# A change to a kernel

A Trainium2 kernel in Tile for eight cores. Each change is traced through the code before it is run; then its result is given, and at the end why.

## The inputs

From the reference program:

~~~python
kernel_name = 'mk_decoder_postln_d1_seqx_r4_3c1b0a'
~~~

The reference program's inputs, by name, type and shape, before any split over the cores:

~~~text
x: bfloat16 [16, 256, 256]
ctx_1024: bfloat16 [16, 256, 256]
L0_attn_Wq: bfloat16 [256, 256]
L0_attn_bq: bfloat16 [256]
L0_attn_Wk: bfloat16 [256, 256]
L0_attn_bk: bfloat16 [256]
L0_attn_Wv: bfloat16 [256, 256]
L0_attn_bv: bfloat16 [256]
L0_attn_Wo: bfloat16 [256, 256]
L0_attn_bo: bfloat16 [256]
L0_xattn_in_proj_w: bfloat16 [768, 256]
L0_xattn_in_proj_b: bfloat16 [768]
L0_xattn_out_proj_w: bfloat16 [256, 256]
L0_xattn_out_proj_b: bfloat16 [256]
L0_ffn_router_weight: bfloat16 [32, 256]
L0_ffn_router_bias: bfloat16 [32]
L0_ffn_gate_w: bfloat16 [32, 128, 256]
L0_ffn_up_w: bfloat16 [32, 128, 256]
L0_ffn_down_w: bfloat16 [32, 256, 128]
L0_ffn_shared_gate_w: bfloat16 [256, 256]
L0_ffn_shared_up_w: bfloat16 [256, 256]
L0_ffn_shared_down_w: bfloat16 [256, 256]
~~~

## The kernel

This version passes the check below.

~~~python
import concourse.bass as bass
import concourse.tile as tile
from concourse import mybir
BF = mybir.dt.bfloat16
HF = mybir.dt.float16
F32 = mybir.dt.float32
U32 = mybir.dt.uint32
A = mybir.AluOpType
AF = mybir.ActivationFunctionType
AX = mybir.AxisListType
EPS = 1e-5
ALWAYS = 12
STEPS = [12, 16, 20]
SIZES = [4, 4, 12]
LAG = 3
def input_shard_spec():
    s = (("core_a", "core_b", "hbm"), None, None)
    return {"x": s, "ctx_1024": s}
def kernel(tc, ins, outs):
    nc = tc.nc
    out = outs[0]
    mm = nc.tensor.matmul
    W = {k: ins["L0_" + k] for k in (
        "attn_Wq", "attn_bq", "attn_Wk", "attn_bk", "attn_Wv", "attn_bv", "attn_Wo", "attn_bo",
        "xattn_in_proj_w", "xattn_in_proj_b", "xattn_out_proj_w", "xattn_out_proj_b",
        "ffn_router_weight", "ffn_router_bias", "ffn_gate_w", "ffn_up_w", "ffn_down_w",
        "ffn_shared_gate_w", "ffn_shared_up_w", "ffn_shared_down_w")}
    with tc.sbuf_pool(name="const", bufs=1) as cp, \
         tc.sbuf_pool(name="work", bufs=2) as wp, \
         tc.psum_pool(name="ps", bufs=6) as pp, \
         tc.psum_pool(name="acc", bufs=1) as ap_:
        def T(shape, dt=BF, name=None):
            return cp.tile(shape, dt, name=name, tag=name)
        def PS(shape, dt=F32):
            return pp.tile(shape, dt, name="ps", tag="ps")
        xf = ins["x"][:, :, :].rearrange("b s d -> (b s) d")
        cf = ins["ctx_1024"][:, :, :].rearrange("b s d -> (b s) d")
        xT = T([128, 2, 512], name="xT")
        nc.sync.dma_start_transpose(xT[:], xf)
        wq = T([128, 2, 256], name="wq")
        wk = T([128, 2, 256], name="wk")
        wv = T([128, 2, 256], name="wv")
        bqc = T([128, 2], name="bqc")
        bkc = T([128, 2], name="bkc")
        bvc = T([128, 2], name="bvc")
        for t, k in ((wq, "attn_Wq"), (wk, "attn_Wk"), (wv, "attn_Wv")):
            nc.scalar.dma_start(out=t[:], in_=W[k][:, :].rearrange("(k p) d -> p k d", p=128))
        with nc.allow_non_contiguous_dma(reason="bias columns"):
            for t, k in ((bqc, "attn_bq"), (bkc, "attn_bk"), (bvc, "attn_bv")):
                nc.gpsimd.dma_start(out=t[:], in_=W[k][:].rearrange("(k p) -> p k", p=128))
        xn = T([128, 4, 256], name="xn")
        nc.gpsimd.dma_start(out=xn[:], in_=xf.rearrange("(t p) d -> p t d", p=128))
        bo_bc = T([128, 256], name="bo_bc")
        nc.gpsimd.dma_start(out=bo_bc[:], in_=W["attn_bo"][:].partition_broadcast(128))
        box_bc = T([128, 256], name="box_bc")
        nc.gpsimd.dma_start(out=box_bc[:], in_=W["xattn_out_proj_b"][:].partition_broadcast(128))
        rb_bc = T([128, 32], name="rb_bc")
        nc.gpsimd.dma_start(out=rb_bc[:], in_=W["ffn_router_bias"][:].partition_broadcast(128))
        bx = T([128, 6], name="bx")
        with nc.allow_non_contiguous_dma(reason="bias columns"):
            nc.gpsimd.dma_start(out=bx[:], in_=W["xattn_in_proj_b"][:].rearrange("(k p) -> p k", p=128))
        ctxT = T([128, 2, 512], name="ctxT")
        nc.sync.dma_start_transpose(ctxT[:], cf)
        wxT = T([128, 2, 768], name="wxT")
        nc.sync.dma_start_transpose(wxT[:], W["xattn_in_proj_w"][:, :])
        woT = T([128, 2, 256], name="woT")
        nc.sync.dma_start_transpose(woT[:], W["attn_Wo"][:, :])
        woxT = T([128, 2, 256], name="woxT")
        nc.sync.dma_start_transpose(woxT[:], W["xattn_out_proj_w"][:, :])
        ctxD = T([128, 2, 8, 2, 64], name="ctxD")
        for k in range(2):
            for h in range(2):
                nc.sync.dma_start(out=ctxD[:, k, :, h, :], in_=ctxT[:, k, :].rearrange("p (c q) -> p c q", c=8))
        rwT = T([128, 2, 32], name="rwT")
        nc.sync.dma_start_transpose(rwT[:], W["ffn_router_weight"][:, :])
        gT = T([128, 2, 34 * 128], name="gT")
        uT = T([128, 2, 34 * 128], name="uT")
        dT = T([128, 34, 256], name="dT")
        gw = W["ffn_gate_w"][:, :, :].rearrange("e i h -> (e i) h")
        uw = W["ffn_up_w"][:, :, :].rearrange("e i h -> (e i) h")
        dw = W["ffn_down_w"][:, :, :].rearrange("e h i -> (e h) i")
        nc.sync.dma_start_transpose(gT[:, :, 32 * 128:], W["ffn_shared_gate_w"][:, :])
        nc.sync.dma_start_transpose(uT[:, :, 32 * 128:], W["ffn_shared_up_w"][:, :])
        nc.sync.dma_start_transpose(dT[:, 32:34, :], W["ffn_shared_down_w"][:, :])
        for c in range(8):
            s = slice(c * 512, (c + 1) * 512)
            nc.sync.dma_start_transpose(gT[:, :, s], gw[s, :])
            nc.sync.dma_start_transpose(uT[:, :, s], uw[s, :])
            nc.sync.dma_start_transpose(dT[:, c * 4:(c + 1) * 4, :].rearrange("p e h -> p (e h)").unsqueeze(1), dw[c * 1024:(c + 1) * 1024, :])
        warm = T([128, 256], name="warm")
        nc.vector.memset(warm[:], 0.0)
        ident = T([128, 128], name="ident")
        nc.gpsimd.memset(ident[:], 1.0)
        nc.gpsimd.affine_select(out=ident[:], in_=ident[:], pattern=[[-1, 128]], compare_op=A.is_equal, fill=0.0, base=0, channel_multiplier=1)
        identh = T([128, 128], HF, name="identh")
        nc.gpsimd.tensor_copy(identh[:], ident[:])
        maskc = T([128, 8], F32, name="maskc")
        nc.vector.memset(maskc[:], 1.0)
        nc.gpsimd.affine_select(out=maskc[:], in_=maskc[:], pattern=[[-16, 8]], compare_op=A.is_ge, fill=0.0, base=0, channel_multiplier=1)
        nc.gpsimd.affine_select(out=maskc[:], in_=maskc[:], pattern=[[16, 8]], compare_op=A.is_ge, fill=0.0, base=15, channel_multiplier=-1)
        selh = T([128, 16, 64], name="selh")
        nc.gpsimd.memset(selh[:], 1.0)
        nc.gpsimd.affine_select(out=selh[:], in_=selh[:], pattern=[[-1, 16], [0, 64]], compare_op=A.is_equal, fill=0.0, base=0, channel_multiplier=1)
        half = T([128, 4], F32, name="half")
        nc.gpsimd.memset(half[:], -0.5)
        iota32 = T([128, 128], F32, name="iota32")
        nc.gpsimd.iota(iota32[:], pattern=[[1, 128]], base=0, channel_multiplier=0, allow_small_or_imprecise_dtypes=True)
        vbd = T([128, 8, 8, 34], name="vbd")
        nc.vector.memset(vbd[:], 0.0)
        nc.vector.memset(vbd[0:64, :, :, 16:17], 1.0)
        nc.vector.memset(vbd[64:128, :, :, 33:34], 1.0)
        revi = T([128, 32], F32, name="revi")
        nc.gpsimd.iota(revi[:], pattern=[[-1, 32]], base=31, channel_multiplier=0, allow_small_or_imprecise_dtypes=True)
        revc = T([128, 1], F32, name="revc")
        nc.gpsimd.iota(revc[:], pattern=[[0, 1]], base=31, channel_multiplier=-1, allow_small_or_imprecise_dtypes=True)
        ecol = T([128, 1], name="ecol")
        nc.vector.memset(ecol[:], 0.0)
        nc.gpsimd.iota(ecol[0:32, :], pattern=[[0, 1]], base=0, channel_multiplier=128, allow_small_or_imprecise_dtypes=True)
        onec = T([128, 128], name="onec")
        nc.vector.memset(onec[:], 1.0)
        negm = T([128, 4, 128], HF, name="negm")
        nc.vector.memset(negm[:], 0.0)
        wt = [T([128, 2, 128], name=f"wt{b}") for b in range(2)]
        mskb = [T([128, 2, 128], name=f"mskb{b}") for b in range(2)]
        tmpx = [T([128, 2, 36], F32, name=f"tmpx{b}") for b in range(2)]
        t8s = [T([128, 2, 8], F32, name=f"t8s{b}") for b in range(2)]
        gsx = [T([128, 2, 8], F32, name=f"gsx{b}") for b in range(2)]
        for b in range(2):
            nc.vector.memset(wt[b][:], 0.0)
            nc.vector.memset(mskb[b][:], 0.0)
            nc.vector.memset(tmpx[b][:], -1e30)
            nc.vector.memset(t8s[b][:], -1e30)
            nc.vector.memset(gsx[b][:], -1e30)
        onef = T([128, 64], F32, name="onef")
        nc.vector.memset(onef[:], 1.0)
        bxf = T([128, 6], F32, name="bxf")
        qb = T([128, 2], F32, name="qb")
        m_sb = T([128, 2, 256], HF, name="m_sb")
        c_sb = T([128, 2], F32, name="c_sb")
        wr = T([128, 2], HF, name="wr")
        rb1 = T([128, 4], F32, name="rb1")
        rbh = T([128, 4], F32, name="rbh")
        rbn = T([128, 4], F32, name="rbn")
        aT = T([128, 2, 512], HF, name="aT")
        g_sb = T([128, 2, 256], HF, name="g_sb")
        bvo = T([128, 256], F32, name="bvo")
        bvx = T([128, 256], F32, name="bvx")
        vw = T([128, 4, 256], HF, name="vw")
        xb = T([128, 4, 256], F32, name="xb")
        kT = T([128, 2, 512], name="kT")
        kbd = [T([128, 8, 8, 64], name=f"kbd{g}") for g in range(2)]
        x1 = T([128, 4, 256], F32, name="x1")
        x1b = T([128, 4, 256], HF, name="x1b")
        x1T = T([128, 2, 512], HF, name="x1T")
        x2b = T([128, 4, 256], HF, name="x2b")
        x2T = T([128, 2, 512], HF, name="x2T")
        qT = T([128, 2, 512], HF, name="qT")
        negmT = T([128, 512], HF, name="negmT")
        pX = T([128, 8, 512], HF, name="pX")
        oT = T([128, 2, 512], HF, name="oT")
        acc = [ap_.tile([128, 2, 256], F32, name=f"accps{b}") for b in range(2)]
        wtT = T([128, 512], name="wtT")
        perm = [T([128, 128], name=f"perm{b}") for b in range(2)]
        wps = [T([32, 256], name=f"wps{b}") for b in range(2)]
        wpd = [nc.dram_tensor(f"wpd{b}", [32, 256], BF, kind="Internal") for b in range(2)]
        steps_ = T([128, 8], F32, name="steps_")
        for i, v in enumerate(STEPS):
            nc.vector.memset(steps_[:, i:i + 1], v + 0.5)
        sizes_ = T([128, 8], F32, name="sizes_")
        for i, v in enumerate(SIZES):
            nc.vector.memset(sizes_[:, i:i + 1], float(v))
        ordi = [T([1, 36], mybir.dt.int32, name=f"ordi{b}") for b in range(2)]
        def wbc(b, p, n=1):
            if b == 0:
                v = kbd[p // 16][:].rearrange("p c h k -> p (c h k)")
                s = p % 16
            elif p < 16:
                v = pX[:].rearrange("p h t -> p (h t)").bitcast(BF)
                s = p
            else:
                v = (xb if p < 24 else x1)[:].rearrange("p t d -> p (t d)").bitcast(BF)
                s = p % 8
            return v.rearrange("p (e t) -> p e t", t=256)[:, s:s + n, :]
        def fill(n, keep=False):
            for _ in range(n):
                mm(acc[1][:, 0, :], lhsT=warm[:, 0:128], rhs=warm[:], start=not keep, stop=not keep, skip_group_check=True)
        def weights_self():
            pm = PS([128, 2, 256])
            for m in range(2):
                for k in range(2):
                    mm(pm[:, m, :], lhsT=wq[:, k, m * 128:(m + 1) * 128], rhs=wk[:, k, :], start=k == 0, stop=k == 1)
            nc.vector.tensor_copy(m_sb[:, 0, :], pm[:, 0, :])
            nc.scalar.copy(m_sb[:, 1, :], pm[:, 1, :])
            c_ps = PS([128, 8])
            for j, (wa, bc) in enumerate(((wk, bqc), (wq, bkc))):
                for m in range(2):
                    for k in range(2):
                        mm(c_ps[:, 2 * j + m:2 * j + m + 1], lhsT=wa[:, k, m * 128:(m + 1) * 128], rhs=bc[:, k:k + 1], start=k == 0, stop=k == 1)
            nc.vector.tensor_copy(c_sb[:], c_ps[:, 0:2])
            nc.vector.tensor_copy(wr[:], c_ps[:, 2:4])
            r_ps = PS([128, 4])
            for t in range(4):
                for k in range(2):
                    mm(r_ps[:, t:t + 1], lhsT=bqc[:, k:k + 1].to_broadcast([128, 128]), rhs=bkc[:, k:k + 1], start=k == 0, stop=False)
                for k in range(2):
                    mm(r_ps[:, t:t + 1], lhsT=xT[:, k, t * 128:(t + 1) * 128], rhs=wr[:, k:k + 1], start=False, stop=k == 1)
            nc.vector.tensor_copy(rb1[:], r_ps[:])
            nc.vector.tensor_scalar(rbh[:], r_ps[:], 0.5, None, A.mult)
            nc.vector.tensor_scalar(rbn[:], r_ps[:], -1.0, None, A.mult)
            for m in range(2):
                ps = PS([128, 512])
                for k in range(2):
                    mm(ps[:], lhsT=m_sb[:, k, m * 128:(m + 1) * 128], rhs=xT[:, k, :], start=k == 0, stop=k == 1)
                if m == 0:
                    nc.vector.tensor_scalar(aT[:, m, :], ps[:], c_sb[:, m:m + 1], None, A.add)
                else:
                    nc.scalar.activation(aT[:, m, :], ps[:], AF.Identity, bias=c_sb[:, m:m + 1])
        def weights_vw():
            pg = PS([128, 2, 256])
            for m in range(2):
                for k in range(2):
                    mm(pg[:, m, :], lhsT=wv[:, k, m * 128:(m + 1) * 128], rhs=woT[:, k, :], start=k == 0, stop=k == 1)
            nc.scalar.copy(g_sb[:], pg[:])
            ps = PS([128, 256])
            for k in range(2):
                mm(ps[:], lhsT=bvc[:, k:k + 1].to_broadcast([128, 128]), rhs=woT[:, k, :], start=k == 0, stop=k == 1)
            nc.vector.tensor_tensor(bvo[:], ps[:], bo_bc[:], A.add)
            nc.gpsimd.tensor_tensor(xb[:], xn[:], bvo[:].unsqueeze(1).to_broadcast([128, 4, 256]), A.add)
        def values_vw(b):
            ps = PS([128, 2, 256])
            for i in range(2):
                t = 2 * b + i
                for k in range(2):
                    mm(ps[:, i, :], lhsT=xT[:, k, t * 128:(t + 1) * 128], rhs=g_sb[:, k, :], start=k == 0, stop=k == 1)
            nc.scalar.copy(vw[:, 2 * b:2 * b + 2, :], ps[:])
        def keys(g):
            if g == 0:
                nc.vector.tensor_copy(bxf[:], bx[:])
                nc.vector.tensor_scalar(qb[:], bx[:, 0:2], 0.25, None, A.mult)
            ps = PS([128, 512])
            for k in range(2):
                mm(ps[:], lhsT=wxT[:, k, 256 + g * 128:256 + (g + 1) * 128], rhs=ctxT[:, k, :], start=k == 0, stop=k == 1)
            nc.scalar.activation(kT[:, g, :], ps[:], AF.Identity, bias=bxf[:, 2 + g:3 + g])
        def keys_bd(g, hs, act=False):
            for h in hs:
                o, i_, m_ = kbd[g][:, :, h, :], kT[:, g, :].rearrange("p (c q) -> p c q", c=8), maskc[:, h:h + 1]
                if act:
                    nc.scalar.activation(o, i_, AF.Copy, scale=m_)
                else:
                    nc.vector.tensor_scalar(o, i_, m_, None, A.mult)
        def bias_x():
            ps = PS([128, 256])
            for k in range(2):
                mm(ps[:], lhsT=bx[:, 4 + k:5 + k].to_broadcast([128, 128]), rhs=woxT[:, k, :], start=k == 0, stop=k == 1)
            nc.vector.tensor_tensor(bvx[:], ps[:], box_bc[:], A.add)
        def values_bd(c2):
            ps = PS([128, 2, 256])
            for j in range(2):
                c = c2 * 2 + j
                for k in range(2):
                    mm(ps[:, j, :], lhsT=ctxD[:, k, c, :, :].rearrange("p a b -> p (a b)"), rhs=wxT[:, k, 512:768], start=k == 0, stop=k == 1)
            for h in range(2):
                nc.scalar.copy(vbd[h * 64:(h + 1) * 64, c2 * 2:c2 * 2 + 2, :, h * 17:h * 17 + 16],
                    ps[h * 64:(h + 1) * 64, :, :].rearrange("p c (a h d) -> p c a h d", a=8, h=2)[:, :, :, h, :])
        def ln_stats(res, keep):
            st = wp.tile([128, 2, 6], F32, name="st", tag="st")
            mv = wp.tile([128, 2, 2], F32, name="mv", tag="mv", bufs=4)
            ve = wp.tile([128, 2], F32, name="ve", tag="ve")
            rs = wp.tile([128, 2], F32, name="rs", tag="rs", bufs=4)
            for i in range(2):
                nc.vector.bn_stats(st[:, i, :], res[:, i, :])
            for i in range(2):
                nc.vector.bn_aggr(mv[:, i, :], st[:, i, :])
            nc.vector.tensor_scalar(ve[:], mv[:, :, 1], EPS, None, A.add)
            nc.gpsimd.tensor_tensor(rs[:], ve[:], half[:, 0:2], A.pow)
            keep += [mv, rs]
        def to_T(dst, src, b):
            pst = PS([128, 2, 256], HF)
            for i in range(2):
                for k in range(2):
                    nc.tensor.transpose(pst[:, k, i * 128:(i + 1) * 128], src[:, 2 * b + i, k * 128:(k + 1) * 128], identh[:])
            nc.scalar.copy(dst[:, :, b * 256:(b + 1) * 256], pst[:])
        def batch(b):
            bs = slice(b * 256, (b + 1) * 256)
            z = PS([128, 2, 256])
            for i in range(2):
                t = 2 * b + i
                for k in range(2):
                    mm(z[:, i, :], lhsT=aT[:, k, t * 128:(t + 1) * 128], rhs=xT[:, k, bs], start=k == 0, stop=k == 1)
            yield "S"
            th1 = wp.tile([128, 2, 256], HF, name="th1", tag="th1")
            th2 = wp.tile([128, 2, 256], HF, name="th2", tag="th2")
            for i in range(2):
                nc.scalar.activation(th1[:, i, :], z[:, i, :], AF.Tanh, bias=rbh[:, 2 * b + i:2 * b + i + 1], scale=0.5)
            for i in range(2):
                nc.scalar.activation(th2[:, i, :], z[:, i, :], AF.Tanh, bias=rb1[:, 2 * b + i:2 * b + i + 1])
            tt = wp.tile([128, 2, 256], F32, name="tt", tag="tt")
            for i in range(2):
                nc.vector.scalar_tensor_tensor(tt[:, i, :], z[:, i, :], rbn[:, 2 * b + i:2 * b + i + 1], th1[:, i, :], A.max, A.add)
            yield "theta"
            nc.vector.scalar_tensor_tensor(tt[:], th2[:], 1.5, tt[:], A.mult, A.add)
            nm = wp.tile([128, 2], F32, name="nm", tag="nm")
            nc.vector.tensor_reduce(nm[:], tt[:], AX.X, A.max, negate=True)
            nm2 = wp.tile([128, 2], F32, name="nm2", tag="nm2")
            nc.vector.tensor_scalar(nm2[:], nm[:], 0.1, None, A.mult)
            p_sb = wp.tile([128, 2, 256], HF, name="p_sb", tag="p_sb")
            sm = wp.tile([128, 2], F32, name="sm", tag="sm")
            for i in range(2):
                nc.scalar.activation(p_sb[:, i, :], tt[:, i, :], AF.Exp, bias=nm2[:, i:i + 1], scale=0.1, accum_out=sm[:, i:i + 1])
            yield "exp"
            rc = wp.tile([128, 2], F32, name="rc", tag="rc")
            pst = PS([128, 2, 256], HF)
            for i in range(2):
                for j in range(2):
                    nc.tensor.transpose(pst[:, j, i * 128:(i + 1) * 128], p_sb[:, i, j * 128:(j + 1) * 128], identh[:])
            pT = wp.tile([128, 2, 256], HF, name="pT", tag="pT")
            nc.vector.tensor_copy(pT[:], pst[:])
            yield "pT"
            nc.vector.reciprocal(rc[:], sm[:])
            res = wp.tile([128, 2, 256], F32, name="res", tag="res")
            ps = PS([128, 2, 256])
            for i in range(2):
                for j in range(2):
                    mm(ps[:, i, :], lhsT=pT[:, j, i * 128:(i + 1) * 128], rhs=vw[:, 2 * b + j, :], start=j == 0, stop=j == 1)
            for i in range(2):
                nc.vector.scalar_tensor_tensor(res[:, i, :], ps[:, i, :], rc[:, i:i + 1], xb[:, 2 * b + i, :], A.mult, A.add)
            l1 = []
            ln_stats(res, l1)
            mv, rs = l1
            yield "ln1"
            nb = wp.tile([128, 1], F32, name="nb", tag="nb")
            nc.vector.scalar_tensor_tensor(nb[:], mv[:, 1, 0:1], -1.0, rs[:, 1:2], A.mult, A.mult)
            nc.vector.tensor_scalar(x1b[:, 2 * b, :], res[:, 0, :], mv[:, 0, 0:1], rs[:, 0:1], A.subtract, A.mult)
            nc.scalar.activation(x1b[:, 2 * b + 1, :], res[:, 1, :], AF.Identity, bias=nb[:], scale=rs[:, 1:2])
            to_T(x1T, x1b, b)
            yield "x1T"
            for i in range(2):
                nc.gpsimd.tensor_scalar(x1[:, 2 * b + i, :], res[:, i, :], mv[:, i, 0:1], rs[:, i:i + 1], A.subtract, A.mult)
            ps = PS([128, 2, 256])
            for g in range(2):
                for k in range(2):
                    mm(ps[:, g, :], lhsT=wxT[:, k, g * 128:(g + 1) * 128], rhs=x1T[:, k, bs], start=k == 0, stop=k == 1)
            for g in range(2):
                nc.scalar.activation(qT[:, g, bs], ps[:, g, :], AF.Identity, bias=qb[:, g:g + 1], scale=0.25)
            yield "q"
            for i in range(2):
                t = 2 * b + i
                for g in range(2):
                    ps = PS([128, 512])
                    for j in range(2):
                        c = 2 * t + j
                        mm(ps[j * 64:(j + 1) * 64, :], lhsT=qT[:, g, c * 64:(c + 1) * 64], rhs=kbd[g][:, c, :, :].rearrange("p h k -> p (h k)"), start=True, stop=True)
                    nc.vector.tensor_reduce(negm[:, t, g * 8:(g + 1) * 8], ps[:].rearrange("p (h k) -> p h k", h=8), AX.X, A.max, negate=True)
                if i == 0:
                    yield "max0"
            yield "max"
            pst = PS([128, 2, 128], HF)
            for i in range(2):
                nc.tensor.transpose(pst[:, i, :], negm[:, 2 * b + i, :], identh[:])
            nc.vector.tensor_copy(negmT[:, bs], pst[:].rearrange("p a b -> p (a b)"))
            nc.gpsimd.tensor_tensor(x1[:, 2 * b:2 * b + 2, :], x1[:, 2 * b:2 * b + 2, :], bvx[:].unsqueeze(1).to_broadcast([128, 2, 256]), A.add)
            yield "negmT"
            for hp2 in range(4):
                ps = PS([128, 2, 256])
                for a in range(2):
                    hp = 2 * hp2 + a
                    g, hh = hp // 4, hp % 4
                    for j in range(4):
                        c = 4 * b + j
                        mm(ps[:, a, j * 64:(j + 1) * 64], lhsT=kbd[g][:, c, 2 * hh:2 * hh + 2, :].rearrange("p h k -> p (h k)"), rhs=qT[:, g, c * 64:(c + 1) * 64], start=a == 0 and j == 0, stop=False, skip_group_check=True)
                for a in range(2):
                    hp = 2 * hp2 + a
                    mm(ps[:, a, :], lhsT=selh[:, 2 * hp:2 * hp + 2, :].rearrange("p h k -> p (h k)"), rhs=negmT[:, bs], start=False, stop=True, skip_group_check=True)
                nc.scalar.activation(pX[:, 2 * hp2:2 * hp2 + 2, bs], ps[:], AF.Exp)
                if hp2 == 1:
                    yield "pX0"
            yield "pX"
            o_sb = wp.tile([128, 2, 8, 2, 16], HF, name="o_sb", tag="o_sb")
            for i in range(2):
                t = 2 * b + i
                ps = PS([128, 8, 34])
                for j in range(2):
                    c = 2 * t + j
                    for hp in range(8):
                        mm(ps[j * 64:(j + 1) * 64, hp, :], lhsT=pX[:, hp, c * 64:(c + 1) * 64], rhs=vbd[:, c, hp, :], start=True, stop=True)
                p5 = ps[:].rearrange("p a (h d) -> p a h d", h=2)
                rcx = wp.tile([128, 8, 2], F32, name="rcx", tag="rcx")
                nc.vector.reciprocal(rcx[:].unsqueeze(3), p5[:, :, :, 16:17])
                nc.vector.tensor_tensor(o_sb[:, i], p5[:, :, :, 0:16], rcx[:].unsqueeze(3).to_broadcast([128, 8, 2, 16]), A.mult)
            yield "o"
            pst = PS([128, 2, 256], HF)
            for i in range(2):
                of = o_sb[:, i].rearrange("p a h d -> p (a h d)")
                for k in range(2):
                    nc.tensor.transpose(pst[:, k, i * 128:(i + 1) * 128], of[:, k * 128:(k + 1) * 128], identh[:])
            nc.scalar.copy(oT[:, :, bs], pst[:])
            yield "oT"
            ps = PS([128, 2, 256])
            for i in range(2):
                t = 2 * b + i
                for k in range(2):
                    mm(ps[:, i, :], lhsT=oT[:, k, t * 128:(t + 1) * 128], rhs=woxT[:, k, :], start=k == 0, stop=k == 1)
            res2 = wp.tile([128, 2, 256], F32, name="res2", tag="res2")
            nc.vector.tensor_tensor(res2[:], ps[:], x1[:, 2 * b:2 * b + 2, :], A.add)
            l2 = []
            ln_stats(res2, l2)
            mv, rs = l2
            yield "ln2"
            nb = wp.tile([128, 1], F32, name="nb", tag="nb")
            nc.vector.scalar_tensor_tensor(nb[:], mv[:, 1, 0:1], -1.0, rs[:, 1:2], A.mult, A.mult)
            nc.vector.tensor_scalar(x2b[:, 2 * b, :], res2[:, 0, :], mv[:, 0, 0:1], rs[:, 0:1], A.subtract, A.mult)
            nc.scalar.activation(x2b[:, 2 * b + 1, :], res2[:, 1, :], AF.Identity, bias=nb[:], scale=rs[:, 1:2])
            to_T(x2T, x2b, b)
            yield "x2T"
            ps = PS([128, 2, 32])
            for i in range(2):
                t = 2 * b + i
                for k in range(2):
                    mm(ps[:, i, :], lhsT=x2T[:, k, t * 128:(t + 1) * 128], rhs=rwT[:, k, :], start=k == 0, stop=k == 1)
            sc = wp.tile([128, 2, 32], F32, name="sc", tag="sc")
            nc.scalar.activation(sc[:], ps[:], AF.Exp, scale=-1.0)
            nc.vector.tensor_scalar(sc[:], sc[:], 1.0, None, A.add)
            nc.vector.reciprocal(sc[:], sc[:])
            sfc = wp.tile([128, 2, 32], F32, name="sfc", tag="sfc")
            nc.vector.tensor_tensor(sfc[:], sc[:], rb_bc[:].unsqueeze(1).to_broadcast([128, 2, 32]), A.add)
            yield "scores"
            m8 = wp.tile([128, 2, 4, 8], F32, name="m8", tag="m8")
            for i in range(2):
                for g in range(4):
                    nc.vector.max(m8[:, i, g, :], sfc[:, i, g * 8:(g + 1) * 8])
            yield ""
            gs = gsx[b]
            nc.vector.tensor_tensor(gs[:, :, 0:4], m8[:, :, :, 0], m8[:, :, :, 1], A.add)
            yield ""
            g8 = wp.tile([128, 2, 8], F32, name="g8", tag="g8")
            for i in range(2):
                nc.vector.max(g8[:, i, :], gs[:, i, :])
            yield ""
            tmp = tmpx[b]
            for i in range(2):
                nc.vector.scalar_tensor_tensor(tmp[:, i, 0:32].rearrange("p (g e) -> p g e", g=4), gs[:, i, 0:4].unsqueeze(2).to_broadcast([128, 4, 8]), g8[:, i, 1:2], sfc[:, i, :].rearrange("p (g e) -> p g e", g=4), A.is_ge, A.mult)
            yield ""
            t8 = wp.tile([128, 2, 8], F32, name="t8", tag="t8")
            for i in range(2):
                nc.vector.max(t8[:, i, :], tmp[:, i, 0:32])
            yield ""
            nc.vector.tensor_copy(t8s[b][:, :, 0:4], t8[:, :, 0:4])
            yield ""
            tr = wp.tile([128, 2, 36], F32, name="tr", tag="tr")
            for i in range(2):
                nc.vector.match_replace(tr[:, i, :], t8s[b][:, i, :], tmp[:, i, :], 1e30)
            yield ""
            nc.vector.tensor_scalar(mskb[b][:, :, 0:32], tr[:, :, 0:32], 1e30, None, A.is_ge)
            yield ""
            cp_ = PS([128, 40])
            for i in range(2):
                mm(cp_[:, 0:32], lhsT=onec[:], rhs=mskb[b][:, i, 0:32], start=i == 0, stop=i == 1)
            for i in range(2):
                mm(cp_[:, 32:33], lhsT=mskb[b][:, i, :], rhs=onec[:, 0:1], start=i == 0, stop=i == 1)
            sel = wp.tile([128, 2, 32], F32, name="sel", tag="sel")
            ssum = wp.tile([128, 2], F32, name="ssum", tag="ssum")
            for i in range(2):
                nc.vector.scalar_tensor_tensor(sel[:, i, :], tr[:, i, 0:32], 1e30, sc[:, i, :], A.is_ge, A.mult, accum_out=ssum[:, i:i + 1])
            yield ""
            nc.vector.tensor_scalar(ssum[:], ssum[:], 1e-20, 0.4, A.add, A.mult)
            yield ""
            key = wp.tile([128, 32], F32, name="key", tag="key")
            nc.vector.scalar_tensor_tensor(key[:], cp_[:, 0:32], 32.0, revi[:], A.mult, A.add)
            yield ""
            keyc = wp.tile([128, 1], F32, name="keyc", tag="keyc")
            nc.vector.scalar_tensor_tensor(keyc[:], cp_[:, 32:33], 32.0, revc[:], A.mult, A.add)
            yield ""
            act = wp.tile([128, 1], BF, name="act", tag="act")
            nc.vector.tensor_scalar(act[:], cp_[:, 32:33], 0.5, None, A.is_ge)
            yield ""
            rank = wp.tile([128, 1], F32, name="rank", tag="rank")
            junk = wp.tile([128, 32], F32, name="junk", tag="junk")
            nc.vector.scalar_tensor_tensor(junk[:], key[:], keyc[:], onec[:, 0:32], A.is_gt, A.mult, accum_out=rank[:])
            yield ""
            nc.vector.reciprocal(ssum[:], ssum[:])
            yield ""
            nc.vector.tensor_scalar(perm[b][:], iota32[:], rank[:], None, A.is_equal)
            yield ""
            op_ = PS([128, 40])
            mm(op_[:, 0:32], lhsT=ecol[:].to_broadcast([128, 128]), rhs=perm[b][:, 0:32], start=True, stop=True)
            mm(op_[:, 32:33], lhsT=act[:].to_broadcast([128, 128]), rhs=onec[:, 0:1], start=True, stop=True)
            nc.vector.tensor_tensor(wt[b][:, :, 0:32], sel[:], ssum[:].unsqueeze(2).to_broadcast([128, 2, 32]), A.mult)
            yield ""
            nc.vector.tensor_copy(ordi[b][:, 0:33], op_[0:1, 0:33])
            cntp = wp.tile([128, 1], F32, name="cntp", tag="cntp")
            junk2 = wp.tile([128, 3], F32, name="junk2", tag="junk2")
            nc.vector.scalar_tensor_tensor(junk2[:], steps_[:, 0:3], op_[:, 32:33], sizes_[:, 0:3], A.is_lt, A.mult, accum_out=cntp[:])
            nc.vector.tensor_scalar(ordi[b][:, 33:34], cntp[0:1, :], float(ALWAYS - LAG), None, A.add)
            yield ""
            pst = PS([128, 2, 128], BF)
            for i in range(2):
                nc.tensor.transpose(pst[:, i, :], wt[b][:, i, :], ident[:])
            nc.vector.tensor_copy(wtT[:, bs], pst[:].rearrange("p a b -> p (a b)"))
            yield ""
            pp2 = PS([128, 256])
            mm(pp2[:], lhsT=perm[b][:], rhs=wtT[:, bs], start=True, stop=True)
            nc.vector.tensor_copy(wps[b][:], pp2[0:32, :])
            nc.sync.dma_start(out=wpd[b][:, :], in_=wps[b][:])
            for q in range(0 if b else 2, 8):
                nc.sync.dma_start(out=wbc(b, q * 4, 4), in_=wpd[b][q * 4:(q + 1) * 4, :].partition_broadcast(128))
            yield ""
            yield "routed"
        dTf = dT[:].rearrange("p e h -> p (e h)")
        hds = [[T([128, 256], name=f"hd{b}_{j}") for j in range(4)] for b in range(2)]
        def gate_up(b, off, pcol, slot):
            bs = slice(b * 256, (b + 1) * 256)
            pg = PS([128, 2, 256])
            for j, wT in enumerate((gT, uT)):
                for k in range(2):
                    mm(pg[:, j, :], lhsT=wT[:, k, bass.ds(off, 128)], rhs=x2T[:, k, bs], start=k == 0, stop=k == 1)
            sg = wp.tile([128, 256], BF, name="sg", tag="sg", bufs=4)
            nc.scalar.activation(sg[:], pg[:, 0, :], AF.Silu)
            hd = hds[b][slot]
            if pcol is not None and (b == 1 or pcol >= 8):
                hw = wp.tile([128, 256], BF, name="hw", tag="hw", bufs=4)
                nc.vector.tensor_tensor(hw[:], sg[:], wbc(b, pcol)[:, 0, :], A.mult)
                sg = hw
            elif pcol is not None:
                pw = PS([128, 256])
                mm(pw[:], lhsT=perm[b][:, pcol:pcol + 1].to_broadcast([128, 128]), rhs=wtT[:, bs], start=True, stop=True)
                hw = wp.tile([128, 256], BF, name="hw", tag="hw", bufs=4)
                nc.vector.tensor_tensor(hw[:], sg[:], pw[:], A.mult)
                sg = hw
            nc.vector.tensor_tensor(hd[:], sg[:], pg[:, 1, :], A.mult)
        def down(b, off2, slot, first=False):
            for i in range(2):
                mm(acc[b][:, i, :], lhsT=hds[b][slot][:, i * 128:(i + 1) * 128], rhs=dTf[:, bass.ds(off2, 256)], start=first and i == 0, stop=False, skip_group_check=True)
        why = "a permutation of the expert numbers, computed on this core"
        PE = mybir.EngineType.PE
        pends = [[], []]
        st_ = [{}, {}]
        def push(b, off, off2, pcol, slot):
            gate_up(b, off, pcol, slot)
            pends[b].append((off2, slot))
            if len(pends[b]) > 3:
                pop(b)
        def pop(b):
            off2, slot = pends[b].pop(0)
            down(b, off2, slot, first=isinstance(off2, int) and off2 == 32 * 256)
        def shared(b, last):
            for s in range(2):
                gate_up(b, (32 + s) * 128, None, s)
                pends[b].append(((32 + s) * 256, s))
            if last:
                while pends[0] or pends[1]:
                    pop(0 if pends[0] else 1)
        def load(ap, hi, engines):
            _, v = nc.values_load_multi_w_load_instructions(ap, engines=engines, min_val=0, max_val=hi, skip_runtime_bounds_check_because=why)
            return v
        def loads(b):
            st_[b]["n"] = load(ordi[b][0:1, 32:33], 32, (PE, mybir.EngineType.Activation, mybir.EngineType.DVE))[0]
            st_[b]["m"] = load(ordi[b][0:1, 33:34], 32 - LAG, (PE,))[0]
        def group(b, p0, hook=None):
            offs = load(ordi[b][0:1, p0:p0 + 4], 31 * 128, (PE,))
            for q in range(4):
                push(b, offs[q], offs[q] * 2, p0 + q, (p0 + q) % 4)
                if hook is not None:
                    hook()
        def rest(b):
            last = load(ordi[b][0:1, bass.ds(st_[b]["m"], LAG)], 31 * 128, (PE,))
            last = [(o, o * 2) for o in last]
            for p0, size in zip(STEPS, SIZES):
                with tc.If(st_[b]["n"] > p0):
                    for p1 in range(p0, p0 + size, 4):
                        offs = load(ordi[b][0:1, p1 - 4 * (p1 == p0):p1 + 4], 31 * 128, (PE,))
                        if p1 == p0:
                            pends[b][:] = [(offs[4 - LAG + q] * 2, (p0 - LAG + q) % 4) for q in range(LAG)]
                        for q in range(4):
                            push(b, offs[q - 4], offs[q - 4] * 2, p1 + q, (p1 + q) % 4)
            pends[b][:] = [(last[q][1], (q - LAG) % 4) for q in range(LAG)]
        def residual(b):
            for i in range(2):
                mm(acc[b][:, i, :], lhsT=identh[:], rhs=x2b[:, 2 * b + i, :], start=False, stop=True, skip_group_check=True)
        mine = T([128, 2, 2, 256], name="mine")
        every = [T([128, 8, 512], name=f"every{b}") for b in range(2)]
        of = out[:, :, :].rearrange("(r b) s d -> r b s d", r=8).rearrange("r b (t p) d -> p r b t d", p=128)
        def finish(b):
            st = wp.tile([128, 2, 6], F32, name="st", tag="st")
            mv = wp.tile([128, 2, 2], F32, name="mv", tag="mv", bufs=4)
            ve = wp.tile([128, 2], F32, name="ve", tag="ve")
            rs = wp.tile([128, 2], F32, name="rs", tag="rs", bufs=4)
            for i in range(2):
                nc.vector.bn_stats(st[:, i, :], acc[b][:, i, :])
                yield
            for i in range(2):
                nc.vector.bn_aggr(mv[:, i, :], st[:, i, :])
            nc.vector.tensor_scalar(ve[:], mv[:, :, 1], EPS, None, A.add)
            nc.gpsimd.tensor_tensor(rs[:], ve[:], half[:, 0:2], A.pow)
            yield
            if b:
                nb = wp.tile([128, 1], F32, name="nb", tag="nb")
                nc.vector.scalar_tensor_tensor(nb[:], mv[:, 1, 0:1], -1.0, rs[:, 1:2], A.mult, A.mult)
                nc.scalar.activation(mine[:, b, 1, :], acc[b][:, 1, :], AF.Identity, bias=nb[:], scale=rs[:, 1:2])
                nc.vector.tensor_scalar(mine[:, b, 0, :], acc[b][:, 0, :], mv[:, 0, 0:1], rs[:, 0:1], A.subtract, A.mult)
            else:
                for i in range(2):
                    nc.vector.tensor_scalar(mine[:, b, i, :], acc[b][:, i, :], mv[:, i, 0:1], rs[:, i:i + 1], A.subtract, A.mult)
                    yield
        def exchange(b):
            return tc.collective(replica_groups=[list(range(8))], shared_outs=[every[b][:]], sems=1)
        def send(b, cc):
            (recv,) = cc.sems
            cc.remote_dma_broadcast_einops(every[b][:], mine[:, b, :, :].rearrange("p t d -> p (t d)"), remote_sem=recv, repeat="R p f -> S p R f")
            cc.wait_inc(recv, 16, acquire=[every[b][:]])
        def store(b):
            for r in range(8):
                eng = nc.sync if b == 0 or r % 2 else nc.scalar
                eng.dma_start(out=of[:, r, b], in_=every[b][:, r, :].rearrange("p (t d) -> p t d", t=2))
        E = mybir.EngineType
        with tc.manual_schedule(engines={E.PE, E.Activation, E.DVE, E.Pool}):
            fill(13)
            weights_self()
            its = [batch(b) for b in range(2)]
            def run(b, upto):
                while next(its[b]) != upto:
                    pass
            keys(0)
            run(0, "S")
            run(1, "S")
            keys_bd(0, range(8))
            run(0, "theta")
            run(1, "theta")
            keys(1)
            weights_vw()
            fill(8)
            run(0, "exp")
            values_vw(0)
            fill(8)
            run(1, "exp")
            values_vw(1)
            keys_bd(1, range(4), True)
            run(0, "pT")
            fill(3)
            run(1, "pT")
            fill(3)
            run(0, "ln1")
            values_bd(0)
            run(1, "ln1")
            values_bd(1)
            fill(8)
            run(0, "x1T")
            fill(3)
            run(1, "x1T")
            fill(3)
            keys_bd(1, range(4, 8))
            run(0, "q")
            run(1, "q")
            for s in ("max0", "max"):
                for b in range(2):
                    run(b, s)
                    values_bd(2 + b) if s == "max" else None
            bias_x()
            fill(6)
            for s in ("negmT", "pX0", "pX"):
                run(0, s)
                run(1, s)
            for s, f in (("o", 2), ("oT", 3), ("ln2", 10), ("x2T", 4)):
                run(0, s)
                fill(f)
                run(1, s)
                fill(f)
            run(0, "scores")
            run(1, "scores")
            shared(0, False)
            shared(1, False)
            def step(b, n=1):
                for _ in range(n):
                    if next(its[b], None) is None:
                        return
            live = [0, 1]
            s = 0
            while live:
                for b in list(live):
                    if next(its[b]) == "routed":
                        live.remove(b)
                if s == 1:
                    while pends[0] or pends[1]:
                        pop(0 if pends[0] else 1)
                elif s < 11:
                    fill(2, s > 1)
                s += 1
            loads(0)
            for p0 in range(0, ALWAYS, 4):
                group(0, p0)
            loads(1)
            rest(0)
            fin = [finish(b) for b in range(2)]
            def tail0():
                if pends[0]:
                    pop(0)
                    if not pends[0]:
                        residual(0)
                else:
                    next(fin[0], None)
            with exchange(0) as cc:
                for p0 in range(0, ALWAYS, 4):
                    group(1, p0, tail0)
                send(0, cc)
            store(0)
            with exchange(1) as cc:
                rest(1)
                while pends[1]:
                    pop(1)
                residual(1)
                for _ in fin[1]:
                    pass
                send(1, cc)
            store(1)
~~~

## The check

Each version is built for the chip and then run in the instruction-level simulator with its race detector on. The run must end, and the outputs must be finite and agree with the reference within bounds. A version can fail by a data race, a semaphore race, a deadlock, NaN or inf, wrong values, a read of memory that it has not written, or a refusal by the build. The simulator fills memory that was never written with NaN and refuses most reads of bytes that still belong to an earlier tile. Tile gives a tile its slot at its first write; tiles of one tag take their slots in the order in which the code first writes them, while other ready work may be reordered; a deadlock over slots is found when the kernel is built.

## Change 1, to the kernel above

~~~diff
--- before.py
+++ after.py
@@ -492,6 +492,7 @@
             nc.vector.scalar_tensor_tensor(junk2[:], steps_[:, 0:3], op_[:, 32:33], sizes_[:, 0:3], A.is_lt, A.mult, accum_out=cntp[:])
             nc.vector.tensor_scalar(ordi[b][:, 33:34], cntp[0:1, :], float(ALWAYS - LAG), None, A.add)
             yield ""
+            yield "ordered"
             pst = PS([128, 2, 128], BF)
             for i in range(2):
                 nc.tensor.transpose(pst[:, i, :], wt[b][:, i, :], ident[:])
@@ -555,8 +556,13 @@
         def loads(b):
             st_[b]["n"] = load(ordi[b][0:1, 32:33], 32, (PE, mybir.EngineType.Activation, mybir.EngineType.DVE))[0]
             st_[b]["m"] = load(ordi[b][0:1, 33:34], 32 - LAG, (PE,))[0]
+        ahead = {}
+        def ahead_load(b, p0):
+            ahead[b, p0] = load(ordi[b][0:1, p0:p0 + 4], 31 * 128, (PE,))
         def group(b, p0, hook=None):
-            offs = load(ordi[b][0:1, p0:p0 + 4], 31 * 128, (PE,))
+            if (b, p0) not in ahead:
+                ahead_load(b, p0)
+            offs = ahead[b, p0]
             for q in range(4):
                 push(b, offs[q], offs[q] * 2, p0 + q, (p0 + q) % 4)
                 if hook is not None:
@@ -565,7 +571,7 @@
             last = load(ordi[b][0:1, bass.ds(st_[b]["m"], LAG)], 31 * 128, (PE,))
             last = [(o, o * 2) for o in last]
             for p0, size in zip(STEPS, SIZES):
-                with tc.If(st_[b]["n"] > p0):
+                with tc.If(st_[b]["n"] > p0, preferred_fallthrough_block=False if size > 4 else None):
                     for p1 in range(p0, p0 + size, 4):
                         offs = load(ordi[b][0:1, p1 - 4 * (p1 == p0):p1 + 4], 31 * 128, (PE,))
                         if p1 == p0:
@@ -619,74 +625,72 @@
             def run(b, upto):
                 while next(its[b]) != upto:
                     pass
+            def step(b, n=1):
+                for _ in range(n):
+                    if next(its[b], "end") in ("routed", "ordered", "end"):
+                        return
             keys(0)
             run(0, "S")
+            weights_vw()
+            keys_bd(0, range(4))
+            run(0, "theta")
+            values_vw(0)
             run(1, "S")
-            keys_bd(0, range(8))
-            run(0, "theta")
+            fill(4)
+            run(0, "exp")
+            keys_bd(0, range(4, 8))
+            fill(4)
+            run(0, "pT")
             run(1, "theta")
             keys(1)
-            weights_vw()
-            fill(8)
-            run(0, "exp")
-            values_vw(0)
-            fill(8)
+            values_vw(1)
+            run(0, "ln1")
             run(1, "exp")
-            values_vw(1)
             keys_bd(1, range(4), True)
-            run(0, "pT")
-            fill(3)
+            fill(6)
+            run(0, "x1T")
+            keys_bd(1, range(4, 8))
             run(1, "pT")
-            fill(3)
-            run(0, "ln1")
+            run(0, "q")
             values_bd(0)
+            run(0, "max0")
             run(1, "ln1")
+            run(0, "max")
             values_bd(1)
-            fill(8)
-            run(0, "x1T")
-            fill(3)
             run(1, "x1T")
-            fill(3)
-            keys_bd(1, range(4, 8))
-            run(0, "q")
+            run(0, "negmT")
             run(1, "q")
-            for s in ("max0", "max"):
-                for b in range(2):
-                    run(b, s)
-                    values_bd(2 + b) if s == "max" else None
+            run(0, "pX0")
+            run(1, "max0")
+            run(0, "pX")
             bias_x()
-            fill(6)
-            for s in ("negmT", "pX0", "pX"):
-                run(0, s)
+            run(0, "o")
+            run(1, "max")
+            run(0, "oT")
+            run(1, "negmT")
+            run(0, "ln2")
+            values_bd(2)
+            run(1, "pX0")
+            run(0, "x2T")
+            run(1, "pX")
+            run(0, "scores")
+            values_bd(3)
+            for s in ("o", "oT", "ln2", "x2T", "scores"):
+                step(0, 3)
                 run(1, s)
-            for s, f in (("o", 2), ("oT", 3), ("ln2", 10), ("x2T", 4)):
-                run(0, s)
-                fill(f)
-                run(1, s)
-                fill(f)
-            run(0, "scores")
-            run(1, "scores")
+                fill(2)
             shared(0, False)
             shared(1, False)
-            def step(b, n=1):
-                for _ in range(n):
-                    if next(its[b], None) is None:
-                        return
-            live = [0, 1]
-            s = 0
-            while live:
-                for b in list(live):
-                    if next(its[b]) == "routed":
-                        live.remove(b)
-                if s == 1:
-                    while pends[0] or pends[1]:
-                        pop(0 if pends[0] else 1)
-                elif s < 11:
-                    fill(2, s > 1)
-                s += 1
+            step(0, 40)
+            while pends[0] or pends[1]:
+                pop(0 if pends[0] else 1)
             loads(0)
+            ahead_load(0, 0)
+            step(0, 40)
             for p0 in range(0, ALWAYS, 4):
-                group(0, p0)
+                group(0, p0, lambda: step(1, 2))
+            step(1, 40)
+            step(1, 40)
             loads(1)
             rest(0)
             fin = [finish(b) for b in range(2)]
~~~

### Trace

1. Hunks in order.
 - `yield "ordered"` is added after `ordi[b]` is written; it touches no bytes.
 - `ahead`/`ahead_load` move the register load of `ordi[b][0:1, p0:p0+4]`; `group` uses the stored values.
 - `tc.If(..., preferred_fallthrough_block=...)` adds a branch layout argument.
 - The top-level sequence is rewritten. It reorders uses of the PSUM tag `ps` (6 slots), `vw`, `xb`, `kbd`, `vbd`, `bvx`, `x1`, `acc[1]`, and the tail of batch 1's routing now runs inside `group(0, ...)` through a hook.

2. Stop strings. After `"scores"` the yields of one batch are: eight from `m8` to `mskb`, then `sel` 9, `ssum` 10, `key` 11, `keyc` 12, `act` 13, `rank` 14, reciprocal 15, `perm` 16, `op_` 17, `ordi` 18, `"ordered"` 19, `wtT` 20, the DMAs 21, `"routed"` 22. Five calls of `step(0, 3)` reach 15, and `step(0, 40)` stops at 19. So `ordi[0]` is written in the code before `loads(0)` and `ahead_load(0, 0)`; the next `step(0, 40)` reaches 22. `perm[0]`, `wtT` and the weight broadcasts therefore exist before `group(0, 0)`.

3. Batch 1 in the hook: 12 hooks of up to 2 steps. Hooks 1 to 9 make 18, hook 10 returns at 19, hook 11 makes 20 and 21, hook 12 returns at 22. The two `step(1, 40)` calls then get `"end"`. `loads(1)` comes after that, so `ordi[1]` is written before it is loaded.

4. First part of the order. `weights_vw()` now precedes `values_vw(0)`: `g_sb` is written before `mm(... rhs=g_sb ...)`. `xb` is written there too, ahead of `run(0, "ln1")`. `keys(0)` writes `kT[:, 0]` before `keys_bd(0, range(4))`; `keys(1)` precedes both calls of `keys_bd(1, ...)`. The heads 0 to 7 of both `kbd` are complete when `run(0, "max0")` reads `kbd[g][:, c, :, :]`. `values_vw(1)` precedes `run(1, "ln1")`.

5. `vbd`. Batch 0 reads chunks 0 to 3 in `"o"`; `values_bd(0)` and `values_bd(1)` both precede it. Batch 1 reads chunks 4 to 7; `values_bd(2)` and `values_bd(3)` precede `run(1, "o")` in the loop. Every vbd operand has its writer in front.

6. `bvx`. Its writer is the last line of `bias_x()`: `nc.vector.tensor_tensor(bvx[:], ps[:], box_bc[:], A.add)`. No memset or other write touches it; it is made by `bvx = T([128, 256], F32, name="bvx")`. Its reader is in `batch`, between `yield "max"` and `yield "negmT"`: `nc.gpsimd.tensor_tensor(x1[:, 2 * b:2 * b + 2, :], ..., bvx[:].unsqueeze(1).to_broadcast([128, 2, 256]), A.add)`. Does `bias_x()` still come first?

7. Old order: `bias_x()`, `fill(6)`, then the loop over `("negmT", "pX0", "pX")`; writer first. New order: `run(0, "max")`, `values_bd(1)`, `run(1, "x1T")`, `run(0, "negmT")`, `run(1, "q")`, `run(0, "pX0")`, `run(1, "max0")`, `run(0, "pX")`, `bias_x()`. The generator resumed by `run(0, "negmT")` issues the Pool add for `b = 0` before it yields `"negmT"`. The writer is traced four calls later. For batch 1, `run(1, "negmT")` is after `bias_x()`, so only batch 0 is affected.

8. Can the schedule put it right? Dependencies follow the traced accesses: the add has no earlier write of `bvx` to depend on, and the later write is ordered behind the read as write-after-read. Pool is under the manual schedule and keeps the written order. Since a tile takes its slot at its first write, `bvx` does not even have a filled slot at this read. The 1024 bytes per partition that the add consumes were never written as `bvx`. The sum would go to `x1`, then `res2` and the output of batch 0. This fault needs no particular timing.

9. Remaining places: PSUM slots. `z` of batch 1 lives from `"S"` to `"theta"`, with only `pst` of batch 0 allocated between; small beside 6. In the hook `cp_` lives from yield 9 to yield 13, across about two pushes of `pg` and `pw` each. Could that fill all six? The pushes' tiles are freed by their own DVE and ScalarE readers, and with slots taken from those free, `cp_`, `op_` and one or two pushes fit. No certain cycle appears.

10. Reuse of buffers by weight broadcasts. Batch 0's `wbc(0, p)` overwrites `kbd`; batch 1's last use of `kbd` is in `"pX"`, before `step(0, 40)` reaches the DMAs. Batch 1's `wbc(1, p)` overwrites `pX`, `xb` and `x1`, whose last readers (`"o"`, `"ln1"`, `"ln2"`) of both batches precede the hook. Tracked accesses order these.

11. `acc[1]`. The old `fill(2, s > 1)` calls with `keep` ran after accumulation began; the new ones all precede `shared(...)`. The first pop of expert 32 for batch 1 uses `start=first and i == 0`, and the Trainium skill's page on PSUM says such a matmul clears the written bits over the whole bank, so the filled values are overwritten. No sum is polluted.

12. `preferred_fallthrough_block`: the Trainium skill does not say what it accepts, and nothing printed refuses it. Weighing: the read of `bvx` by batch 0 ahead of its only write is certain on every schedule; the slot question of step 9 is at most possible. The forecast is that the check stops at a read of memory never written, rather than later at a NaN in the output.

Verdict before the run: it reads memory that it has not written, or goes out of bounds (chance of passing: 3 in 100).

### Result

The version read memory that it had not written, or went out of bounds.

~~~text
concourse.bass_interp.WorkerFailure: Worker process crashed during simulation: 1 (exit code 1), 2 (exit code 1), 3 (exit code 1), 4 (exit code 1), 5 (exit code 1), 6 (exit code 1), 7 (exit code 1), 8 (exit code 1)
Worker 1 raised RuntimeError: Attempt to read data for sbuf tensor bvx_241 (id: 62) accessed memory that's uninitialized
(The other workers' errors are in this exception's `raised`, and on stderr.)
~~~

## Trying a fix

Step 7 found it: `bvx_241` in the message is the `bvx` that the Pool add inside `run(0, "negmT")` reads four calls before `bias_x()` writes it. The repair must put that sole writer ahead of this reader, keeping the new interleaving otherwise.

~~~diff
--- before.py
+++ after.py
@@ -659,4 +659,5 @@
             values_bd(1)
             run(1, "x1T")
+            bias_x()
             run(0, "negmT")
             run(1, "q")
@@ -664,5 +665,4 @@
             run(1, "max0")
             run(0, "pX")
-            bias_x()
             run(0, "o")
             run(1, "max")
~~~

`bias_x()` now writes all of `bvx` before either batch's add, and its own inputs come from the opening DMAs. Its one `ps` tile is read at once by VectorE, so six slots still suffice. `g_sb`, `xb`, `kbd` and `vbd` also have their writers in front. What remains is a fault in the hook or the broadcasts that the early stop hid; the recounted yields and last readers show none. Chance of passing: 88 in 100.

The patched version passed the check.

The run confirms that one call, moved ahead of its first reader, clears the fault; the patched version was not run on a chip. The patch cures it and keeps the rest of the interleaving, giving up only the later place of `bias_x()`. A place right after `run(0, "max")` would also precede both readers. "reads four calls before `bias_x()` writes it" is miscounted: four calls stand between, and `bias_x()` is the fifth after `run(0, "negmT")`.

## Why change 1 failed

The deciding rule is that most reads need an earlier write of the same bytes through the same tile. It comes from the stated check. Before the change, `bias_x()` and `fill(6)` stood before the loop that ran `"negmT"` for both batches, and that order protected the add.

A chip would be harmed as well, though this was not run: the code adds whatever 1024 bytes per partition lie there into batch 0's residual, in place of the sum that `bias_x()` makes: the value bias put through `woxT`, plus the output-projection bias.

The trace in hindsight. The forecast was right, and for the real cause. Steps 6 and 7 decided it. Step 7 is false in one count: "The writer is traced four calls later". Four calls stand between, and `bias_x()` is the fifth.

The patched version keeps the rest of the change, which settles for the check the doubt in step 9 about `ps` slots, where "fit" was a guess, and the one in step 12 about `preferred_fallthrough_block`, where the trace had no evidence either way. Neither was a second fault.

To carry over. When a generator-driven schedule is reordered, list for each helper such as `bias_x()` the bytes that it writes, and find the first segment, of any batch in the new order, that reads them. The helper's call must stand before the call that resumes that segment.
